# A change to a kernel

A Trainium2 kernel in Tile for eight cores. Each change is traced through the code before it is run; then its result is given, and at the end why.

## The inputs

From the reference program:

~~~python
kernel_name = 'mk_xattn_ffn_d1_seqx_r4_7411a9'
~~~

The reference program's inputs, by name, type and shape, before any split over the cores:

~~~text
x: bfloat16 [2, 512, 256]
ctx_1024: bfloat16 [2, 1024, 256]
L0_xattn_cos: bfloat16 [1024, 32]
L0_xattn_sin: bfloat16 [1024, 32]
L0_xattn_ln_lat_g: bfloat16 [256]
L0_xattn_ln_lat_b: bfloat16 [256]
L0_xattn_ln_ctx_g: bfloat16 [256]
L0_xattn_ln_ctx_b: bfloat16 [256]
L0_xattn_Wq: bfloat16 [256, 1024]
L0_xattn_Wkv: bfloat16 [256, 2048]
L0_xattn_Wo: bfloat16 [1024, 256]
L0_xattn_bo: bfloat16 [256]
L0_ffn_wg: bfloat16 [256, 8]
L0_ffn_W: bfloat16 [8, 256, 256]
L0_ffn_b: bfloat16 [8, 256]
~~~

## The kernel

This version passes the check below.

~~~python
import numpy as np
import concourse.bass as bass
from concourse import mybir
from concourse.masks import make_identity
BF = mybir.dt.bfloat16
F32 = mybir.dt.float32
U32 = mybir.dt.uint32
I32 = mybir.dt.int32
AF = mybir.ActivationFunctionType
OP = mybir.AluOpType
ET = mybir.EngineType
HD = 64
D = 256
EPS = 1e-5
SHIFT = -60.0
E_HI = float(np.exp(np.float64(11.0 + SHIFT)))
E_LO = float(np.exp(np.float64(-11.0 + SHIFT)))
SCALE = 0.125
Z_MIN = float(E_HI * 2.0 ** -20)
NE = 8
CAP = 128.0
GROUPS = [list(range(8))]
ALL = ("core_a", "core_b", "hbm")
def input_shard_spec():
    return {
        "x": ("core_a", ("core_b", "hbm"), None),
        "ctx_1024": ("core_a", ("core_b", "hbm"), None),
        "L0_xattn_Wq": (None, ALL),
    }
def kernel(tc, ins, outs):
    nc = tc.nc
    v, s, g, t, sy = nc.vector, nc.scalar, nc.gpsimd, nc.tensor, nc.sync
    out = outs[0]
    Wkv = ins["L0_xattn_Wkv"]
    with tc.sbuf_pool(name="c", bufs=1) as cp, tc.sbuf_pool(name="w", bufs=2) as wp, \
            tc.psum_pool(name="ps", bufs=1) as pp:
        def big(name):
            return pp.tile([128, 1024], F32, name=name, tag="big", bufs=2)
        def bigb(name):
            return pp.tile([128, 2048], BF, name=name, tag="big", bufs=2)
        def one(name, dt=F32):
            return pp.tile([128, 512 if dt == F32 else 1024], dt, name=name, tag="one", bufs=2)
        def onx(name, shape=(128, 512)):
            return pp.tile(list(shape), F32, name=name, tag="onx", bufs=2)
        x_sb = cp.tile([128, D], BF, name="x_sb")
        ctx_sb = cp.tile([128, 2, D], BF, name="ctx_sb")
        wk_sb = cp.tile([128, 2, 128], BF, name="wk_sb")
        wv_sb = cp.tile([128, 2, 1024], BF, name="wv_sb")
        wq_sb = cp.tile([128, 2, 128], BF, name="wq_sb")
        cs_sb = cp.tile([128, 2, 4, 2, 32], BF, name="cs_sb")
        gbr = [cp.tile([4, 128], BF, name=f"gbr{i}") for i in range(2)]
        wo_sb = cp.tile([128, 8, D], BF, name="wo_sb")
        we_sb = [cp.tile([128, 4, 2, D], BF, name=f"we_sb{i}") for i in range(2)]
        weT = cp.tile([128, 2, NE * D], BF, name="weT")
        wg_sb = cp.tile([128, 2, NE], BF, name="wg_sb")
        bo_sb = cp.tile([128, D], BF, name="bo_sb")
        be_sb = cp.tile([128, D], BF, name="be_sb")
        for i, nm in ((2, "L0_xattn_ln_ctx_g"), (3, "L0_xattn_ln_ctx_b"), (0, "L0_xattn_ln_lat_g"), (1, "L0_xattn_ln_lat_b")):
            j = 2 * (i % 2)
            g.dma_start(out=gbr[i // 2][j:j + 2, :], in_=ins[nm][:].rearrange("(k p) -> k p", p=128))
        pid = sy.partition_id()
        s.dma_start(out=ctx_sb[:], in_=ins["ctx_1024"][0, :, :].rearrange("(p t) d -> p t d", t=2))
        s.dma_start(out=x_sb[:], in_=ins["x"][0, :, :])
        for a, nm in enumerate(("L0_xattn_cos", "L0_xattn_sin")):
            s.dma_start(out=cs_sb[:, a], in_=ins[nm][:, :].rearrange("(g p t) c -> p g t c", g=4, t=2))
        s.preload_act_table_set("natural_log_exp_and_others")
        wkv_v = Wkv[:, :].rearrange("(k p) c -> p k c", p=128)
        sy.dma_start(out=wk_sb[:], in_=wkv_v[:, :, bass.ds(pid * 128, 128)])
        sy.dma_start(out=wq_sb[:], in_=ins["L0_xattn_Wq"][:, :].rearrange("(k p) c -> p k c", p=128))
        sy.dma_start(out=wv_sb[:], in_=wkv_v[:, :, 1024:2048])
        sy.dma_start(out=wg_sb[:], in_=ins["L0_ffn_wg"][:, :].rearrange("(k p) e -> p k e", p=128))
        sy.dma_start(out=bo_sb[:], in_=ins["L0_xattn_bo"][:].rearrange("(o d) -> o d", o=1).to_broadcast([128, D]))
        v.memset(be_sb[:], 0.0)
        sy.dma_start(out=be_sb[0:NE, :], in_=ins["L0_ffn_b"][:, :])
        def late_loads():
            we_v = ins["L0_ffn_W"][:, :, :].rearrange("e (q p) h -> p e q h", p=128)
            for i in range(2):
                sy.dma_start(out=we_sb[i][:], in_=we_v[:, 4 * i:4 * i + 4])
            sy.dma_start(out=wo_sb[:], in_=ins["L0_xattn_Wo"][:, :].rearrange("(k p) d -> p k d", p=128))
        ident = cp.tile([128, 128], BF, name="ident")
        ones_row = cp.tile([1, 128], BF, name="ones_row")
        eps_c = cp.tile([128, 2], F32, name="eps_c")
        vs = [cp.tile([128, 8, 2, HD + 1], BF, name=f"vs{i}") for i in range(2)]
        va = [cp.tile([128, 8, 2, HD + 1], BF, name=f"va{i}") for i in range(2)]
        zw = cp.tile([128, 512], BF, name="zw")
        wsw = cp.tile([128, 2, 2, HD], BF, name="wsw")
        csx = cp.tile([128, 2, 2, 4, 4, 32], BF, name="csx")
        cT = [cp.tile([128, 2, 512], BF, name=f"cT{i}") for i in range(2)]
        iota_e = cp.tile([128, NE], F32, name="iota_e")
        Lm = cp.tile([128, 128], BF, name="Lm")
        pmt = cp.tile([128, 16, 128], BF, name="pmt")
        pm = cp.tile([128, 8, 128], BF, name="pm")
        st = cp.tile([128, 3, 6], F32, name="st")
        mv = cp.tile([128, 3, 2], F32, name="mv")
        lnv = cp.tile([128, 3], F32, name="lnv")
        rs = cp.tile([128, 3], F32, name="rs")
        xn = cp.tile([128, 1, D], BF, name="xn")
        ctxn = cp.tile([128, 2, D], BF, name="ctxn")
        xTl = cp.tile([128, 2, 2, 64], BF, name="xTl")
        cTl = [cp.tile([128, 2, 128], BF, name=f"cTl{i}") for i in range(2)]
        xall = [cp.tile([128, 8, 2, 64], BF, name=f"xall{i}") for i in range(2)]
        call = [cp.tile([128, 8, 2, 128], BF, name=f"call{i}") for i in range(2)]
        gbf = [cp.tile([128, 4], F32, name=f"gbf{i}") for i in range(2)]
        qT0 = [cp.tile([128, 256], BF, name=f"qT0{n}") for n in range(2)]
        qT1 = cp.tile([128, 2, 256], BF, name="qT1")
        qT = [[qT0[0][:], qT0[1][:]], [qT1[:, 0], qT1[:, 1]]]
        kT = [[[cp.tile([128, 256], BF, name=f"kT{b}{i}{u}") for u in range(2)] for i in range(2)] for b in range(2)]
        on = [[cp.tile([128, 2, 2, HD], BF, name=f"on{b}{n}") for n in range(2)] for b in range(2)]
        ot = cp.tile([128, 8, 2, 64], BF, name="ot")
        rcv = cp.tile([128, 8, 2, 64], BF, name="rcv")
        oh_all = cp.tile([128, 8, NE], BF, name="oh_all")
        ohb = cp.tile([128, NE], BF, name="ohb")
        zok = cp.tile([128, 16], BF, name="zok")
        zbad = cp.tile([1, 16], F32, name="zbad")
        zsum = cp.tile([1, 1], F32, name="zsum")
        zflag = cp.tile([1, 1], I32, name="zflag")
        ones_col = cp.tile([128, 1], BF, name="ones_col")
        ohT = cp.tile([128, 128], BF, name="ohT")
        fin = cp.tile([128, D], BF, name="fin")
        fin_all = [cp.tile([32, 8, D], BF, name=f"fin_all{b}") for b in range(4)]
        def warm(ps, n):
            for _ in range(n):
                t.matmul(ps, zw[:, 0:128], zw[:], start=True, stop=True)
        def rstd(lo, hi, scale, col):
            s.activation(lnv[:, lo:hi], mv[:, lo:hi, 1], AF.Ln, scale=scale, bias=eps_c[:, col:col + 1])
            s.activation(rs[:, lo:hi], lnv[:, lo:hi], AF.Exp, scale=-0.5)
        def norm(dst, src, i):
            v.tensor_scalar(dst, src, mv[:, i, 0:1], rs[:, i:i + 1], op0=OP.subtract, op1=OP.mult)
        def aff(dst, src, gi, k):
            v.tensor_scalar(dst, src, gbf[gi][:, k:k + 1], gbf[gi][:, 2 + k:3 + k], op0=OP.mult, op1=OP.add)
        def load_gb(gi):
            gps = one("gps", BF)
            t.transpose(gps[:, 0:4], gbr[gi][:], ident[0:4, 0:4])
            v.tensor_copy(gbf[gi][:], gps[:, 0:4])
        def cs_build(eng, a, i):
            src = cs_sb[:, a, :, i].unsqueeze(2).to_broadcast([128, 4, 4, 32])
            if eng is s:
                s.copy(csx[:, i, a], src)
            else:
                eng.tensor_copy(csx[:, i, a], src)
        def cs_transp(i):
            cps = bigb("cps")
            for a in range(2):
                for j in range(4):
                    c = a * 512 + j * 128
                    t.transpose(cps[:, c:c + 128], csx[:, i, a, j].rearrange("p r c -> p (r c)"), ident[:])
            return cps
        def transp(tp, c0, src):
            for k in range(2):
                t.transpose(tp[:, c0 + k * 128:c0 + (k + 1) * 128], src[:, k * 128:(k + 1) * 128], ident[:])
        def we_transp(q, tp):
            for k in range(2):
                for e in range(2):
                    for fq in range(2):
                        c = k * 512 + e * 256 + fq * 128
                        ee = 2 * q + e
                        t.transpose(tp[:, c:c + 128], we_sb[ee // 4][:, ee % 4, fq, k * 128:(k + 1) * 128], ident[:])
        def we_evac(eng, q, tp):
            dst, src = weT[:, :, q * 512:(q + 1) * 512], tp[:, 0:1024].rearrange("p (k n) -> p k n", k=2)
            if eng is s:
                s.copy(dst, src)
            else:
                v.tensor_copy(dst, src)
        def mm_k(b, i, kk, g0):
            for w in range(2):
                for k in range(2):
                    lhs = wk_sb[:, k] if w == 0 else wsw[:, k].rearrange("p h c -> p (h c)")
                    t.matmul(kk[:, w * 256:(w + 1) * 256], lhs, call[i][:, b * 4 + g0:b * 4 + g0 + 2, k], start=k == 0, stop=k == 1)
        def ev_k(b, i, kk, eng, g0):
            sl = slice(g0 * 128, (g0 + 2) * 128)
            t1 = wp.tile([128, 2, 256], BF, name="kt1", bufs=2)
            v.tensor_tensor(t1[:], kk[:].rearrange("p (w n) -> p w n", w=2), cT[i][:, :, sl], op=OP.mult)
            eng.tensor_tensor(kT[b][i][g0 // 2][:], t1[:, 0], t1[:, 1], op=OP.add)
        def mm_q(b, n, dst):
            for k in range(2):
                t.matmul(dst, wq_sb[:, k], xall[n][:, b * 4:(b + 1) * 4, k], start=k == 0, stop=k == 1)
        def mm_v(i, q, vv):
            for k in range(2):
                t.matmul(vv[:], cTl[i][:, k], wv_sb[:, k, q * 512:(q + 1) * 512], start=k == 0, stop=k == 1)
        def ev_v(eng, i, q, vv):
            dst = vs[i][:, q * 4:(q + 1) * 4, :, 0:HD]
            src = vv[:].rearrange("p (s h c) -> p s h c", s=4, h=2)
            if eng is s:
                s.copy(dst, src)
            else:
                v.tensor_copy(dst, src)
        P = {}
        O = {}
        cnt = {}
        def qk(b, n, i, gp):
            ps = big("sps")
            for u in range(2):
                for h in range(2):
                    c = h * 512 + u * 256
                    t.matmul(ps[:, c:c + 256], kT[b][i][gp][h * 64:(h + 1) * 64, u * 128:(u + 1) * 128],
                             qT[b][n][h * 64:(h + 1) * 64], start=True, stop=True)
            p_sb = wp.tile([128, 2, 2, 256], BF, name="p_sb", bufs=12)
            s.activation(p_sb[:].rearrange("p h i n -> p (h i n)"), ps[:], AF.Exp, scale=SCALE, bias=SHIFT)
            P[b, n, i, gp] = p_sb
        def cl(key):
            v.tensor_scalar(P[key][:], P[key][:], E_HI, E_LO, op0=OP.min, op1=OP.max)
        def av(b, n, i, gp):
            if (b, n) not in O:
                O[b, n] = pp.tile([128, 4, HD + 1], F32, name="ops", tag="onx", bufs=2)
                cnt[b, n] = 0
            for h in range(2):
                for u in range(2):
                    for jj in range(2):
                        cnt[b, n] += 1
                        t.matmul(O[b, n][:, jj * 2 + h], P[b, n, i, gp][:, h, u, jj * 128:(jj + 1) * 128], va[i][:, b * 4 + gp * 2 + u, h],
                                 start=cnt[b, n] == 1, stop=cnt[b, n] == 32, skip_group_check=True)
        def fin_o(b, n):
            rz = wp.tile([128, 4, 1], F32, name="rz", bufs=2)
            v.reciprocal(rz[:], O[b, n][:, :, HD:HD + 1])
            v.tensor_tensor(on[b][n][:].rearrange("p j h d -> p (j h) d"), O[b, n][:, :, 0:HD], rz[:].to_broadcast([128, 4, HD]), op=OP.mult)
        def check_z(b, n):
            i = (b * 2 + n) * 4
            v.tensor_scalar(zok[:, i:i + 4], O[b, n][:, :, HD], Z_MIN, None, op0=OP.is_ge)
        def safe_attn(fs, ft, fo):
            qcat = wp.tile([128, 2, 512], BF, name="qcat", bufs=1)
            for b in range(2):
                for n in range(2):
                    v.tensor_copy(qcat[:, b, n * 256:(n + 1) * 256], qT[b][n])
            with tc.For_i(0, 2, 1) as n:
                with tc.For_i(0, 2, 1) as jj:
                    for b in range(2):
                        qc = wp.tile([128, 128], BF, name="qcur", bufs=1)
                        lgt = wp.tile([128, 1024], F32, name="lgt", bufs=1)
                        mx = wp.tile([128, 1], F32, name="mx", bufs=1)
                        p_n = wp.tile([128, 1024], BF, name="p_n", bufs=1)
                        p_t = wp.tile([128, 8, 128], BF, name="p_t", bufs=1)
                        o_n = wp.tile([128, 2, HD], BF, name="o_n", bufs=1)
                        v.tensor_copy(qc[:], qcat[:, b, bass.ds(n * 256 + jj * 128, 128)])
                        for h in range(2):
                            hs = slice(h * 64, (h + 1) * 64)
                            for i in range(2):
                                for u in range(2):
                                    c = (i * 2 + u) * 256
                                    t.matmul(fs[:, c:c + 256], qc[hs, :], kT[b][i][u][hs, :], start=True, stop=True)
                            v.tensor_scalar(lgt[:], fs[:], SCALE, 11.0, op0=OP.mult, op1=OP.min)
                            v.tensor_scalar(lgt[:], lgt[:], -11.0, None, op0=OP.max)
                            v.reduce_max(mx[:], lgt[:], axis=mybir.AxisListType.X)
                            v.tensor_scalar(mx[:], mx[:], -1.0, None, op0=OP.mult)
                            s.activation(p_n[:], lgt[:], AF.Exp, bias=mx[:])
                            for c in range(8):
                                t.transpose(ft[:, c * 128:(c + 1) * 128], p_n[:, c * 128:(c + 1) * 128], ident[:])
                            v.tensor_copy(p_t[:].rearrange("p c q -> p (c q)"), ft[:, 0:1024])
                            for c in range(8):
                                t.matmul(fo[:, 0:HD + 1], p_t[:, c], va[c // 4][:, b * 4 + c % 4, h], start=c == 0, stop=c == 7)
                            v.reciprocal(mx[:], fo[:, HD:HD + 1])
                            v.tensor_scalar(o_n[:, h], fo[:, 0:HD], mx[:], None, op0=OP.mult)
                        t.transpose(ft[:, 0:128], o_n[:].rearrange("p h d -> p (h d)"), ident[:])
                        o_t = wp.tile([128, 2, 64], BF, name="o_t", bufs=1)
                        v.tensor_copy(o_t[:].rearrange("p s f -> p (s f)"), ft[:, 0:128])
                        g.tensor_copy(ot[:, bass.ds(b * 4 + jj * 2, 2), bass.ds(n, 1), :].rearrange("p s n f -> p s (n f)"), o_t[:])
        def otr(b, n, tp):
            for jj in range(2):
                t.transpose(tp[:, jj * 128:(jj + 1) * 128], on[b][n][:, jj].rearrange("p h d -> p (h d)"), ident[:])
        def ev_otr(b, n, tp):
            v.tensor_copy(ot[:, b * 4:(b + 1) * 4, n], tp[:, 0:256].rearrange("p (s f) -> p s f", f=64))
        with tc.manual_schedule(engines={ET.PE, ET.Activation, ET.DVE, ET.Pool}):
            make_identity(nc, ident[:])
            v.memset(zw[:], 0.0)
            v.memset(ones_row[:], 1.0)
            v.memset(ones_col[:], 1.0)
            v.memset(eps_c[:, 0:1], EPS)
            v.memset(eps_c[:, 1:2], EPS * EPS)
            for i in range(2):
                v.memset(vs[i][:, :, :, HD:HD + 1], 1.0)
            shared = [xall[0][:], xall[1][:], call[0][:], call[1][:], va[0][:], va[1][:], rcv[:], oh_all[:], fin_all[0][:], fin_all[1][:], fin_all[2][:], fin_all[3][:]]
            with tc.collective(replica_groups=GROUPS, shared_outs=shared, sems=12) as cc:
                def bcast(i, dst, src, pat="R p k n -> S p R k n"):
                    cc.remote_dma_broadcast_einops(dst[:], src, remote_sem=cc.sems[i], repeat=pat)
                    cc.wait_inc(cc.sems[i], 16, acquire=[dst[:]])
                def a2a():
                    cc.remote_dma_broadcast_einops(rcv[:], ot[:], remote_sem=cc.sems[3], rearrange="R p S n f -> S p R n f")
                    cc.wait_inc(cc.sems[3], 16, acquire=[rcv[:]])
                def a2a_v(i):
                    flat = [x[:].rearrange("p s h c -> p s (h c)") for x in (va[i], vs[i])]
                    cc.remote_dma_broadcast_einops(flat[0], flat[1], remote_sem=cc.sems[10 + i], rearrange="R p S f -> S p R f")
                    cc.wait_inc(cc.sems[10 + i], 16, acquire=[va[i][:]])
                wu = big("wu")
                warm(wu[:, 0:512], 8)
                cs_build(g, 0, 0)
                cs_build(g, 1, 0)
                v.bn_stats(st[:, 1], ctx_sb[:, 0])
                v.bn_aggr(mv[:, 1], st[:, 1])
                rstd(1, 2, 1.0, 0)
                v.bn_stats(st[:, 0], x_sb[:])
                v.bn_aggr(mv[:, 0], st[:, 0])
                rstd(0, 1, 1.0 + EPS, 1)
                v.bn_stats(st[:, 2], ctx_sb[:, 1])
                norm(ctxn[:, 0], ctx_sb[:, 0], 1)
                v.bn_aggr(mv[:, 2], st[:, 2])
                rstd(2, 3, 1.0, 0)
                load_gb(1)
                tpc = one("tpc", BF)
                transp(tpc, 0, ctxn[:, 0])
                norm(xn[:, 0], x_sb[:], 0)
                for k in range(2):
                    aff(cTl[0][:, k], tpc[:, k * 128:(k + 1) * 128], 1, k)
                bcast(1, call[0], cTl[0][:])
                warm(wu[:, 0:512], 1)
                g.tensor_copy(wsw[:, :, :, 32:64], wk_sb[:].rearrange("p k (h c) -> p k h c", h=2)[:, :, :, 0:32])
                g.tensor_scalar(wsw[:, :, :, 0:32], wk_sb[:].rearrange("p k (h c) -> p k h c", h=2)[:, :, :, 32:64], -1.0, None, op0=OP.mult)
                cs_build(s, 0, 1)
                cs_build(s, 1, 1)
                load_gb(0)
                tpx = one("tpx", BF)
                transp(tpx, 0, xn[:, 0])
                for k in range(2):
                    aff(xTl[:, :, k], tpx[:, k * 128:(k + 1) * 128].rearrange("p (u n) -> p u n", u=2), 0, k)
                bcast(0, xall[0], xTl[:, 0])
                bcast(8, xall[1], xTl[:, 1])
                cps0 = cs_transp(0)
                s.copy(cT[0][:], cps0[:, 0:1024].rearrange("p (a n) -> p a n", a=2))
                norm(ctxn[:, 1], ctx_sb[:, 1], 2)
                cps1 = cs_transp(1)
                s.copy(cT[1][:], cps1[:, 0:1024].rearrange("p (a n) -> p a n", a=2))
                tpc = one("tpc", BF)
                transp(tpc, 0, ctxn[:, 1])
                for k in range(2):
                    aff(cTl[1][:, k], tpc[:, k * 128:(k + 1) * 128], 1, k)
                bcast(2, call[1], cTl[1][:])
                vv = [one("vv00"), onx("vv01")]
                mm_v(0, 0, vv[0])
                mm_v(0, 1, vv[1])
                ev_v(v, 0, 0, vv[0])
                g.iota(iota_e[:], pattern=[[1, NE]], base=0, channel_multiplier=0, allow_small_or_imprecise_dtypes=True)
                g.memset(ohT[:], 0.0)
                g.memset(Lm[:], 1.0)
                g.affine_select(out=Lm[:], in_=Lm[:], compare_op=OP.is_ge, fill=0.0, base=-1,
                                pattern=[[1, 128]], channel_multiplier=-1)
                g.memset(pmt[:, 0:8], 1.0)
                g.memset(pmt[:, 8:16], 0.0)
                order = []
                for b in range(2):
                    order += [(b, n, 0, gp) for n in range(2) for gp in range(2)]
                    order += [(b, n, 1, gp) for n in range(2) for gp in range(2)]
                L = len(order)
                ev_v(s, 0, 1, vv[1])
                a2a_v(0)
                ka = one("ka")
                mm_k(0, 0, ka, 0)
                ev_k(0, 0, ka, v, 0)
                va1 = one("vv10")
                mm_v(1, 0, va1)
                qa = onx("qa")
                mm_q(0, 0, qa[:, 0:256])
                s.copy(qT[0][0], qa[:, 0:256])
                kb = onx("kb")
                mm_k(0, 0, kb, 2)
                ev_v(s, 1, 0, va1)
                qk(*order[0])
                ev_k(0, 0, kb, v, 2)
                qc = onx("qc")
                mm_q(0, 1, qc[:, 0:256])
                v.tensor_copy(qT[0][1], qc[:, 0:256])
                vb1 = one("vv11")
                mm_v(1, 1, vb1)
                ev_v(v, 1, 1, vb1)
                a2a_v(1)
                qk(*order[1])
                def f_q():
                    qq = one("qq")
                    for n in range(2):
                        mm_q(1, n, qq[:, n * 256:(n + 1) * 256])
                    return lambda: v.tensor_copy(qT1[:].rearrange("p n c -> p (n c)"), qq[:, 0:512])
                def f_k(b, i, g0, eng):
                    kk = one("kk")
                    mm_k(b, i, kk, g0)
                    return lambda: ev_k(b, i, kk, eng, g0)
                def f_late():
                    v.memset(wo_sb[0:1, 0, 0:1], 0.0)
                    for i in range(2):
                        v.memset(we_sb[i][0:1, 0, 0, 0:1], 0.0)
                    late_loads()
                def f_we(q, eng):
                    tp = one("wtp", BF)
                    we_transp(q, tp)
                    return lambda: we_evac(eng, q, tp)
                def f_otr(b, n):
                    tp = one("otp", BF)
                    otr(b, n, tp)
                    return lambda: ev_otr(b, n, tp)
                fill = {2: lambda: f_k(0, 1, 0, v), 3: lambda: f_k(0, 1, 2, v), 4: lambda: f_k(1, 0, 0, v), 5: f_q, 6: lambda: f_k(1, 0, 2, v),
                        8: lambda: f_k(1, 1, 0, v), 10: lambda: f_k(1, 1, 2, v)}
                avs = {3: (0,), 4: (1,), 7: (2, 3), 9: (4, 5), 11: (6, 7), 12: (8, 9), 13: (10,), 14: (11,), 15: (12,)}
                for c in range(2, L):
                    qk(*order[c])
                    cl(order[c - 2])
                    if c in fill:
                        fill[c]()()
                    if c == 4:
                        f_late()
                    if c == 14:
                        g.tensor_copy(pm[:], pmt[:, bass.ds(8 - g.partition_id(), 8), :])
                    for a in avs.get(c, ()):
                        av(*order[a])
                    if c == 9:
                        fin_o(0, 0)
                        check_z(0, 0)
                    if c == 11:
                        fin_o(0, 1)
                        check_z(0, 1)
                    if c == 12:
                        f_otr(0, 0)()
                    if c == 13:
                        f_otr(0, 1)()
                av(*order[13])
                check_z(1, 1)
                cl(order[14])
                check_z(1, 0)
                fin_o(1, 0)
                av(*order[14])
                wt = [one("wtp", BF)]
                we_transp(0, wt[0])
                cl(order[15])
                zps = big("zps")
                t.matmul(zps[0:1, 0:16], ones_col[:], zok[:], start=True, stop=True)
                av(*order[15])
                v.tensor_scalar(zbad[:], zps[0:1, 0:16], 1.0, None, op0=OP.mult, op1=OP.add, accum_out=zsum[:])
                v.tensor_scalar(zflag[:], zsum[:], 2047.5, None, op0=OP.is_lt)
                we_evac(s, 0, wt[0])
                ev10 = f_otr(1, 0)
                x1 = onx("x1")
                for src in (x_sb, bo_sb):
                    for n in range(2):
                        sl = slice(n * 64, (n + 1) * 64)
                        t.matmul(x1[sl, 0:D], ident[:, sl], src[:], start=src is x_sb, stop=False, skip_group_check=True)
                zv = nc.values_load(zflag[0:1, 0:1], min_val=0, max_val=1)
                fin_o(1, 1)
                ev10()
                f_otr(1, 1)()
                fs = big("fs")
                ft = bigb("ft")
                fo = one("fo")
                with tc.If(zv > 0):
                    safe_attn(fs, ft, fo)
                a2a()
                for q, eng in ((1, v), (2, s)):
                    wt.append(one("wtp", BF))
                    we_transp(q, wt[q])
                    we_evac(eng, q, wt[q])
                wt.append(one("wtp", BF))
                we_transp(3, wt[3])
                we_evac(v, 3, wt[3])
                ys = [big("y0"), big("y1")]
                for r in range(8):
                    for n in range(2):
                        t.matmul(x1[n * 64:(n + 1) * 64, 0:D], rcv[:, r, n], wo_sb[:, r], start=False, stop=r == 7, skip_group_check=True)
                warm(ys[1][:, 0:512], 5)
                st2 = cp.tile([128, 6], F32, name="st2")
                mv2 = cp.tile([128, 2], F32, name="mv2")
                ln2 = cp.tile([128, 1], F32, name="ln2")
                rs2 = cp.tile([128, 1], F32, name="rs2")
                h_sb = cp.tile([128, D], BF, name="h_sb")
                x1s = cp.tile([128, D], F32, name="x1s")
                hT = cp.tile([128, 2, 128], BF, name="hT")
                v.bn_stats(st2[:], x1[:, 0:D])
                v.bn_aggr(mv2[:], st2[:])
                s.activation(ln2[:], mv2[:, 1:2], AF.Ln, bias=eps_c[:, 0:1])
                s.activation(rs2[:], ln2[:], AF.Exp, scale=-0.5)
                v.tensor_scalar(h_sb[:], x1[:, 0:D], mv2[:, 0:1], None, op0=OP.subtract)
                s.copy(x1s[:], x1[:, 0:D])
                tp = one("htp", BF)
                for k in range(2):
                    t.transpose(tp[:, k * 128:(k + 1) * 128], h_sb[:, k * 128:(k + 1) * 128], ident[:])
                v.tensor_copy(hT[:].rearrange("p k n -> p (k n)"), tp[:, 0:256])
                ys += [one("y2"), onx("y3")]
                lg = onx("lg")
                for k in range(2):
                    t.matmul(lg[:, 0:NE], hT[:, k], wg_sb[:, k], start=k == 0, stop=k == 1)
                ysb = cp.tile([128, NE * D], BF, name="ysb")
                def expert(c):
                    for k in range(2):
                        t.matmul(ys[c][:, 0:512], hT[:, k], weT[:, k, c * 512:(c + 1) * 512], start=k == 0, stop=k == 1)
                def ysb_evac(eng, c):
                    dst, src = ysb[:, c * 512:(c + 1) * 512], ys[c][:, 0:512]
                    if eng is s:
                        s.activation(dst, src, AF.Copy, scale=rs2[:])
                    else:
                        v.tensor_scalar(dst, src, rs2[:], None, op0=OP.mult)
                def diag(eng, e):
                    if eng is s:
                        s.activation(dg[:, e], ident[:], AF.Copy, scale=ohf[:, e:e + 1])
                    else:
                        eng.tensor_scalar(dg[:, e], ident[:], ohf[:, e:e + 1], None, op0=OP.mult)
                m8 = cp.tile([128, 8], F32, name="m8")
                i8 = cp.tile([128, 8], U32, name="i8")
                nm = cp.tile([128, 1], F32, name="nm")
                esum = cp.tile([128, 1], F32, name="esum")
                ej = cp.tile([128, NE], F32, name="ej")
                gate = cp.tile([128, 1], F32, name="gate")
                ohf = cp.tile([128, NE], F32, name="ohf")
                ohg = cp.tile([128, NE], F32, name="ohg")
                kj = cp.tile([128, NE], F32, name="kj")
                kg = cp.tile([128, 1], F32, name="kg")
                dg = cp.tile([128, NE, 128], BF, name="dg")
                expert(0)
                expert(1)
                v.max(m8[:], lg[:, 0:NE])
                v.max_index(i8[:], m8[:], lg[:, 0:NE])
                v.tensor_scalar(ohb[:], iota_e[:], i8[:, 0:1], None, op0=OP.is_equal)
                cc.remote_dma_broadcast_einops(oh_all[:], ohb[:], remote_sem=cc.sems[5], repeat="R p e -> S p R e")
                cc.wait_inc(cc.sems[5], 16, acquire=[oh_all[:]])
                v.tensor_scalar(ohf[:], iota_e[:], i8[:, 0:1], None, op0=OP.is_equal)
                v.tensor_scalar(nm[:], m8[:, 0:1], rs2[:], -1.0, op0=OP.mult, op1=OP.mult)
                for e in (6, 7):
                    diag(g, e)
                expert(2)
                expert(3)
                s01 = cp.tile([128, 2], F32, name="s01")
                acc = [cp.tile([128, D], F32, name=f"acc{i}") for i in range(3)]
                v.tensor_scalar(s01[:], ohf[:, 0:2], rs2[:], None, op0=OP.mult)
                s.activation(ej[:], lg[:, 0:NE], AF.Exp, bias=nm[:], scale=rs2[:], accum_out=esum[:])
                ysb_evac(s, 1)
                for e in (2, 3):
                    diag(v, e)
                v.tensor_scalar(acc[0][:], ys[0][:, 0:D], s01[:, 0:1], None, op0=OP.mult)
                v.reciprocal(gate[:], esum[:])
                v.tensor_scalar(ohg[:], ohf[:], gate[:], None, op0=OP.mult)
                v.scalar_tensor_tensor(acc[1][:], ys[0][:, D:2 * D], s01[:, 1:2], acc[0][:], op0=OP.mult, op1=OP.add)
                for e in (4, 5):
                    diag(v, e)
                tpo = one("tpo", BF)
                t.transpose(tpo[0:NE, 0:128], ohb[:], ident[:])
                ysb_evac(s, 2)
                ysb_evac(s, 3)
                v.tensor_copy(ohT[0:NE, :], tpo[0:NE, 0:128])
                yo = big("yo")
                loc = big("loc")
                t.matmul(loc[:, 0:NE], Lm[:], ohb[:], start=True, stop=False)
                for c in range(8):
                    t.matmul(loc[:, 0:NE], pm[:, c], oh_all[:, c], start=False, stop=c == 7)
                for e in range(2, 6):
                    t.matmul(yo[:, 0:D], dg[:, e], ysb[:, e * D:(e + 1) * D], start=e == 2, stop=False)
                t.matmul(yo[:, 0:D], ohT[:], be_sb[:], start=False, stop=False)
                for e in range(6, NE):
                    t.matmul(yo[:, 0:D], dg[:, e], ysb[:, e * D:(e + 1) * D], start=False, stop=e == NE - 1)
                v.scalar_tensor_tensor(kj[:], loc[:, 0:NE], CAP, ohg[:], op0=OP.is_lt, op1=OP.mult, accum_out=kg[:])
                v.scalar_tensor_tensor(acc[2][:], acc[1][:], kg[:], x1s[:], op0=OP.mult, op1=OP.add)
                v.scalar_tensor_tensor(fin[:], yo[:, 0:D], kg[:], acc[2][:], op0=OP.mult, op1=OP.add)
                fsem = [4, 6, 7, 9]
                for b in range(4):
                    cc.remote_dma_broadcast_einops(fin_all[b][:], fin[b * 32:(b + 1) * 32, :], remote_sem=cc.sems[fsem[b]], repeat="R p f -> S p R f")
                for b in range(4):
                    cc.wait_inc(cc.sems[fsem[b]], 16, acquire=[fin_all[b][:]])
        out_v = out[:, :, :].rearrange("b (j u i) f -> u i (b j) f", u=4, i=32)
        for b in range(4):
            eng = sy if b % 2 == 0 else s
            eng.dma_start(out=out_v[b], in_=fin_all[b][:])
~~~

## The check

Each version is built for the chip and then run in the instruction-level simulator with its race detector on. The run must end, and the outputs must be finite and agree with the reference within bounds. A version can fail by a data race, a semaphore race, a deadlock, NaN or inf, wrong values, a read of memory that it has not written, or a refusal by the build. The simulator fills memory that was never written with NaN and refuses most reads of bytes that still belong to an earlier tile. Tile gives a tile its slot at its first write; tiles of one tag take their slots in the order in which the code first writes them, while other ready work may be reordered; a deadlock over slots is found when the kernel is built.

## Change 1, to the kernel above

~~~diff
--- before.py
+++ after.py
@@ -220,38 +220,43 @@
             qcat = wp.tile([128, 2, 512], BF, name="qcat", bufs=1)
             for b in range(2):
                 for n in range(2):
-                    v.tensor_copy(qcat[:, b, n * 256:(n + 1) * 256], qT[b][n])
+                    g.tensor_copy(qcat[:, b, n * 256:(n + 1) * 256], qT[b][n])
             with tc.For_i(0, 2, 1) as n:
                 with tc.For_i(0, 2, 1) as jj:
                     for b in range(2):
                         qc = wp.tile([128, 128], BF, name="qcur", bufs=1)
                         lgt = wp.tile([128, 1024], F32, name="lgt", bufs=1)
+                        mxt = wp.tile([128, 512], F32, name="mxt", bufs=1)
                         mx = wp.tile([128, 1], F32, name="mx", bufs=1)
                         p_n = wp.tile([128, 1024], BF, name="p_n", bufs=1)
                         p_t = wp.tile([128, 8, 128], BF, name="p_t", bufs=1)
                         o_n = wp.tile([128, 2, HD], BF, name="o_n", bufs=1)
-                        v.tensor_copy(qc[:], qcat[:, b, bass.ds(n * 256 + jj * 128, 128)])
+                        o_t = wp.tile([128, 2, 64], BF, name="o_t", bufs=1)
+                        g.tensor_copy(qc[:], qcat[:, b, bass.ds(n * 256 + jj * 128, 128)])
                         for h in range(2):
                             hs = slice(h * 64, (h + 1) * 64)
                             for i in range(2):
                                 for u in range(2):
                                     c = (i * 2 + u) * 256
                                     t.matmul(fs[:, c:c + 256], qc[hs, :], kT[b][i][u][hs, :], start=True, stop=True)
-                            v.tensor_scalar(lgt[:], fs[:], SCALE, 11.0, op0=OP.mult, op1=OP.min)
-                            v.tensor_scalar(lgt[:], lgt[:], -11.0, None, op0=OP.max)
-                            v.reduce_max(mx[:], lgt[:], axis=mybir.AxisListType.X)
-                            v.tensor_scalar(mx[:], mx[:], -1.0, None, op0=OP.mult)
+                            s.mul(lgt[:], fs[:], SCALE)
+                            g.tensor_scalar(lgt[:], lgt[:], 11.0, -11.0, op0=OP.min, op1=OP.max)
+                            src, w = lgt, 512
+                            while w:
+                                g.tensor_tensor(mxt[:, 0:w], src[:, 0:w], src[:, w:2 * w], op=OP.max)
+                                src, w = mxt, w // 2
+                            g.tensor_scalar(mx[:], mxt[:, 0:1], -1.0, None, op0=OP.mult)
                             s.activation(p_n[:], lgt[:], AF.Exp, bias=mx[:])
                             for c in range(8):
                                 t.transpose(ft[:, c * 128:(c + 1) * 128], p_n[:, c * 128:(c + 1) * 128], ident[:])
-                            v.tensor_copy(p_t[:].rearrange("p c q -> p (c q)"), ft[:, 0:1024])
+                            s.copy(p_t[:].rearrange("p c q -> p (c q)"), ft[:, 0:1024])
                             for c in range(8):
                                 t.matmul(fo[:, 0:HD + 1], p_t[:, c], va[c // 4][:, b * 4 + c % 4, h], start=c == 0, stop=c == 7)
-                            v.reciprocal(mx[:], fo[:, HD:HD + 1])
-                            v.tensor_scalar(o_n[:, h], fo[:, 0:HD], mx[:], None, op0=OP.mult)
+                            s.activation(mx[:], fo[:, HD:HD + 1], AF.Ln)
+                            s.activation(mx[:], mx[:], AF.Exp, scale=-1.0)
+                            s.activation(o_n[:, h], fo[:, 0:HD], AF.Copy, scale=mx[:])
                         t.transpose(ft[:, 0:128], o_n[:].rearrange("p h d -> p (h d)"), ident[:])
-                        o_t = wp.tile([128, 2, 64], BF, name="o_t", bufs=1)
-                        v.tensor_copy(o_t[:].rearrange("p s f -> p (s f)"), ft[:, 0:128])
+                        s.copy(o_t[:].rearrange("p s f -> p (s f)"), ft[:, 0:128])
                         g.tensor_copy(ot[:, bass.ds(b * 4 + jj * 2, 2), bass.ds(n, 1), :].rearrange("p s n f -> p s (n f)"), o_t[:])
         def otr(b, n, tp):
             for jj in range(2):
@@ -428,13 +433,13 @@
                     for n in range(2):
                         sl = slice(n * 64, (n + 1) * 64)
                         t.matmul(x1[sl, 0:D], ident[:, sl], src[:], start=src is x_sb, stop=False, skip_group_check=True)
-                zv = nc.values_load(zflag[0:1, 0:1], min_val=0, max_val=1)
                 fin_o(1, 1)
                 ev10()
                 f_otr(1, 1)()
                 fs = big("fs")
                 ft = bigb("ft")
                 fo = one("fo")
+                zv = nc.values_load(zflag[0:1, 0:1], engines=(ET.PE, ET.Activation, ET.Pool, ET.SP), min_val=0, max_val=1)
                 with tc.If(zv > 0):
                     safe_attn(fs, ft, fo)
                 a2a()
~~~

### Trace

1. The hunks, in order.
 - Hunk 1a: the `qcat` copies move from `v` to `g`, SBUF to SBUF.
 - Hunk 1b: new tile `mxt` [128, 512] F32, one buffer in `wp`, 2048 bytes per partition. The `o_t` tile call moves up. The `qc` copy, which has a loop-register offset, moves to `g`.
 - Hunk 1c: the scale of `fs` goes to `s.mul`, the clamp to one `g.tensor_scalar`, the maximum to a halving tree of `g.tensor_tensor`, and the negation to `g`.
 - Hunk 1d: the evacuations of `ft` go to `s.copy`; the reciprocal becomes Ln then Exp on `s`, and the normalisation a Copy with `scale=mx[:]`.
 - Hunk 2: `values_load` moves below `fo = one("fo")` and names the engines PE, Activation, Pool and SP, so DVE is left out.

2. Operands against memories. GpSimd cannot touch PSUM, as the Trainium skill's PSUM page states. The new `g` instructions touch `qcat`, `qT[b][n]`, `qc`, `lgt`, `mxt` and `mx`. All come from `cp` or `wp`, which are SBUF pools. The PSUM tiles `fs`, `ft` and `fo` are now read only by `s`: `s.mul(lgt[:], fs[:], SCALE)`, two `s.copy` from `ft`, the Ln from `fo[:, HD:HD + 1]` and the Copy from `fo[:, 0:HD]`. ScalarE may read PSUM at any dtype, so the BF reads of `ft` are legal. None of the new instructions writes PSUM from ScalarE or Pool.

3. Does the halving tree cover all 1024 columns and stop?
 - First trip: `src=lgt`, w=512. `mxt[:, 0:512]` = max of `lgt[:, 0:512]` and `lgt[:, 512:1024]`; every column of `mxt` is written here.
 - Second trip: `src=mxt`, w=256, reading 0:256 and 256:512, both written. A middle trip, w=16, reads 0:16 and 16:32.
 - Last trip: w=1, reading columns 0 and 1 and writing column 0. Then w becomes 0 and the loop ends.
 - The output coincides exactly with input 0 and is disjoint from input 1, so no element is overwritten before its own read.
 - All ten inputs and outputs start at partition 0, and each Q7 core works on its own 16 partitions, so consecutive Pool steps do not cross cores. Tile also orders each step through `mxt`.

4. Does the arithmetic agree with the removed one? Formerly min(x·0.125, 11), then max with -11. Now x·0.125 is written to F32 `lgt`, then min 11 and max -11 in one instruction. The values are the same up to rounding. `mx` is the negated row maximum, as before.

5. Is the reciprocal by logarithm safe? After subtracting the maximum, each `fo` sum holds at least one term of 1 and at most 1024, because `va` carries the ones column from `vs`. Ln then lies in [0, 6.94], and Exp with `scale=-1.0` gives 1/sum. The error is around the activation tables' budget, far below the BF rounding of `o_n`. Ln and Exp share the set named in `preload_act_table_set("natural_log_exp_and_others")`; copy is in every set, as the Trainium skill's ScalarE page says. `scale=mx[:]` is a [128, 1] F32 operand, which that page allows.

6. Is `mx` reused while still read? Pool writes `mx`, ACT reads it as bias, then ACT writes Ln into it, Exp into it, and reads it as scale. On h=1 Pool writes it again after the Copy of h=0. These are accesses to one tile, and Tile places the waits, including those between ACT instructions. The same holds for `lgt`: ACT writes, Pool rewrites, Pool and ACT read.

7. Slots and space. `mxt` adds 2 KiB. The large parts of SBUF are `p_sb` at 24 KiB, `fin_all` at 16 KiB, and weights and shared buffers of 4 to 8 KiB each, well under the roughly 208 KiB usable. Moving `o_t = wp.tile(...)` does not move its first write, which is the `s.copy` at the end of the b trip, so its place in slot order is unchanged.
 PSUM: `fs`, `ft` (tag "big") and `fo` (tag "one") are still first written inside the branch, after `zps` and the last `otp`. After the branch come `wtp` on "one" and `y0`, `y1` on "big". The last readers are now ACT instead of DVE, which alters only whose tick a release needs.

8. `zflag` and the moved load. `zflag` is written by DVE from `zsum` before `we_evac(s, 0, wt[0])`. The load still follows that write. Between the old and new place lie `fin_o(1, 1)`, `ev10()` and `f_otr(1, 1)()`, none of which touch `zflag` or use `zv`. The PE transposes for `f_otr(1, 1)` wait on DVE's `fin_o(1, 1)`, and DVE waits on nothing behind the load. No cycle forms.

9. Who inside the branch needs `zv`? `safe_attn` now has `t`, `s` and `g` only: no `v.` line remains in it, including the loop-register users `qc` and the write of `ot`. PE, Activation and Pool all hold `zv`. DVE has no body instruction to skip, so it needs no condition for work of its own.

10. Does DVE still meet the branch through `For_i`? The default back edge is described as an all-engine barrier. If that barrier included DVE inside a branch that DVE does not test, it could hang, or the builder would refuse the block. The printed lines do not show how `tc.If` and `For_i` choose their engines. The explicit `engines=` argument shows that a value may live on a subset, and a nested loop confined to that subset is consistent. No printed line shows a failure, so this remains an uncertainty.

11. Ordering across the branch. DVE's `ev_otr(1, 1)` writes `ot` before the branch; Pool's body copy writes `ot` inside it; `a2a()` reads it afterwards. Tile tracks all three on `ot`. DVE's `we_evac(v, 1, ...)` touches `weT` and a `wtp` tile, neither used in `safe_attn`. That `wtp` is first written by PE, which is behind the branch in its own stream. `qT` and `kT` are only read in the body and have no later writer.

12. Weighing. The body is legal and equivalent. With ordinary logits each Z is near 1024·exp(-60), above `Z_MIN` of about exp(-62.9), so the body is probably skipped. The riskiest new access is the condition missing on DVE; it is closed for body work by the absence of any `v.` instruction in `safe_attn`, while loop barriers stay the residual risk, as a hang or a refusal. The forecast is a pass.

Verdict before the run: it passes the check (chance of passing: 70 in 100).

### Result

The version was refused by the build.

~~~text
AssertionError: tensor_tensor on nc.gpsimd: max with in0 dt.float32, in1 dt.float32 and out dt.float32 has no Pool-engine datapath: with a floating-point out the Pool engine runs only pow, or add, subtract and mult on floating-point inputs (neuron-cc: NCC_IBIR766 "the Pool engine only supports pow/add/subtract/mult for float TensorTensor", or NCC_IXCG966 / NCC_IXCG083 when in0 is a 32- or 64-bit integer); use nc.vector.tensor_tensor
~~~

## Trying a fix

The message refuses a Pool `tensor_tensor` with op max, both inputs and the output float32. The only such line printed is `g.tensor_tensor(mxt[:, 0:w], ..., op=OP.max)`, new in change 1; its first trip, at w=512, already meets the refusal, and all ten trips share it. Step 3 checked coverage and aliasing, never the operation. The Pool `tensor_scalar` clamp stands earlier in the body and was not refused. A repair that keeps `engines=` as it is can supply an Exp bias that avoids overflow without a Vector instruction; with one, DVE enters the branch without `zv`. The row maximum is not needed: the clamp bounds `lgt` to [-11, 11], and softmax allows any common shift. A Pool memset of `mx` to -11.0 supplies it and leaves the Exp line alone. `mxt` then has no use. No other printed Pool `tensor_tensor` takes max.

~~~diff
--- before.py
+++ after.py
@@ -227,5 +227,4 @@
                         qc = wp.tile([128, 128], BF, name="qcur", bufs=1)
                         lgt = wp.tile([128, 1024], F32, name="lgt", bufs=1)
-                        mxt = wp.tile([128, 512], F32, name="mxt", bufs=1)
                         mx = wp.tile([128, 1], F32, name="mx", bufs=1)
                         p_n = wp.tile([128, 1024], BF, name="p_n", bufs=1)
@@ -242,9 +241,5 @@
                             s.mul(lgt[:], fs[:], SCALE)
                             g.tensor_scalar(lgt[:], lgt[:], 11.0, -11.0, op0=OP.min, op1=OP.max)
-                            src, w = lgt, 512
-                            while w:
-                                g.tensor_tensor(mxt[:, 0:w], src[:, 0:w], src[:, w:2 * w], op=OP.max)
-                                src, w = mxt, w // 2
-                            g.tensor_scalar(mx[:], mxt[:, 0:1], -1.0, None, op0=OP.mult)
+                            g.memset(mx[:], -11.0)
                             s.activation(p_n[:], lgt[:], AF.Exp, bias=mx[:])
                             for c in range(8):
~~~

No Pool max between two tensors remains. Exp now yields values from exp(-22) to 1, all normal in BF, and the sums lie between about 2.9e-7 and 1024, so Ln stays within -15.1 and 7 and Exp of its negative is finite. SBUF use falls by 2 KiB per partition. The main risk is a fault the refusal hid: DVE has no `zv`, and the loops or the branch may still want it. That weighs more than the arithmetic. Chance of passing: 72 in 100.

The patched version was refused by the build.

~~~text
ValueError: tc.If if_I-733: instruction I-1877 in arm block tile_context_88_test_kernel_if_I-733_true executes on engine DVE, but the condition value is only available on Activation, PE, Pool, SP — engines without the condition value skip the If's arms entirely, so this work would never execute and anything synchronizing with it would deadlock at the join. Make the condition value available on DVE (e.g. values_load(..., engines=...) or alloc_registers(..., engines=...) that include it), or move this work out of the If.
~~~

### A second try, on top of the first

The first fault is gone: Pool max is no longer refused, and a fault it hid now shows. The message says that instruction I-1877, in the true arm of if_I-733, executes on DVE, while the condition lives on Activation, PE, Pool and SP, the list change 1 put in `engines=`. `safe_attn` has no `v.` line left, so I-1877 is likely something generated for the two `tc.For_i` loops, whose default back edge is a drain and an all-engine barrier; its producer is not printed. Step 10 left exactly this open. A repair must take that DVE work out of the arm. Naming DVE in `engines=` would also answer the message, but would put DVE back behind the branch. Both loops make only two trips, so Python `range(2)` unrolls them, and `bass.ds` accepts the plain offsets.

~~~diff
--- before.py
+++ after.py
@@ -222,6 +222,6 @@
                 for n in range(2):
                     g.tensor_copy(qcat[:, b, n * 256:(n + 1) * 256], qT[b][n])
-            with tc.For_i(0, 2, 1) as n:
-                with tc.For_i(0, 2, 1) as jj:
+            for n in range(2):
+                for jj in range(2):
                     for b in range(2):
                         qc = wp.tile([128, 128], BF, name="qcur", bufs=1)
~~~

With both loops unrolled, the arm holds only PE, Activation and Pool work, with no loop barrier or loop register. The four trips write the same disjoint slices of `ot`. The tiles with `bufs=1` turn over eight times instead of twice per traced body, in the same order that already served b=0 and b=1, so no slot cycle is expected. The remaining risk is that I-1877 came from something else, or that the join involves DVE in another way. Chance of passing: 77 in 100.

The patched version passed the check.

The pass confirms that the arm builds without the two `tc.For_i` loops and with DVE still out of `engines=`; the patched version was not run on a chip. That the loops generated I-1877 was a guess the run supports. "A repair must take that DVE work out of the arm" is false: adding `ET.DVE` is the message's other remedy. The patches cure both faults and give up the row maximum and the runtime loops. No printed line shows that the run took the arm, so the pass does not show that the values computed in it are right.

## Why change 1 failed

Two rules decide the case, and both come from the messages. With a floating-point output, Pool runs as a two-tensor instruction only pow, or add, subtract and mult on floating-point inputs. And an engine that lacks an `If`'s condition value skips its arms, so no instruction inside may execute on that engine. Before the change `v.reduce_max` kept the maximum on VectorE, and `values_load` named no engine subset.

On a chip. The build refuses this version, so no program exists and nothing reaches a chip.

The trace in hindsight. Of the new `g` instructions step 2 asked only whether they touch PSUM, and step 3 did not ask whether Pool has the operator. Step 3's sentence that the output coincides with input 0 is false for the first trip, where input 0 is `lgt` and the output is `mxt`; that slip did no harm. Step 12's statement that the body is legal is the false conclusion that followed. It was assumed that Pool takes any operator that VectorE takes. The kernel's other calls never put a two-tensor operator on Pool: `ev_k` takes an engine argument, but every caller passes `v`. That made the form new and untested, which should have lowered the confidence.

Step 9's count of `v` lines was right, but its conclusion that DVE has no body instruction to skip, on which step 12 called the missing condition closed for body work, did not hold with the loops in place: the second build found one in the arm. Step 10 named the place and the two outcomes, a refusal among them, yet step 12 kept this as a residual risk under a forecast of a pass. The patched version unrolls both loops and passes, which bears the doubt out, though the printed lines do not show what generated the instruction. The row maximum was also not needed, since the clamp already bounds the logits.

To carry over. When instructions move from VectorE to GpSimd, check each operator with its operand dtypes as well as the memory: a float32 two-tensor max has no Pool form, while add, subtract, mult and pow do. When an engine is left out of a branch's condition, check also what the loops inside may generate on it, beyond the written lines.
